# A change to a kernel

A Trainium2 kernel in raw Bass. Each change is traced through the code before it is run; then its result is given, and at the end why.

## The inputs

From the reference program:

~~~python
kernel_name = 'mk_decoder_preln_d4_seqx_r8_e8f1c8'
~~~

The reference program's inputs, by name, type and shape:

~~~text
x: float32 [4, 512, 128]
ctx_1024: float32 [4, 32, 128]
L0_attn_W_kv: float32 [128, 32]
L0_attn_g_kv: float32 [32]
L0_attn_W_kdec: float32 [32, 128]
L0_attn_W_vdec: float32 [32, 128]
L0_attn_W_q: float32 [128, 64]
L0_attn_W_qdec: float32 [64, 128]
L0_attn_W_krope: float32 [128, 512]
L0_attn_W_qrope: float32 [64, 512]
L0_attn_W_o: float32 [128, 128]
L0_xattn_Wq: float32 [128, 128]
L0_xattn_bq: float32 [128]
L0_xattn_Wk: float32 [128, 128]
L0_xattn_bk: float32 [128]
L0_xattn_Wv: float32 [128, 128]
L0_xattn_bv: float32 [128]
L0_xattn_Wo: float32 [128, 128]
L0_xattn_bo: float32 [128]
L0_ffn_rms_weight: float32 [128]
L0_ffn_gate_w: float32 [8, 128]
L0_ffn_w1: float32 [8, 448, 128]
L0_ffn_w2: float32 [8, 128, 448]
L0_ffn_w3: float32 [8, 448, 128]
L1_attn_Wq: float32 [128, 128]
L1_attn_Wk: float32 [128, 128]
L1_attn_Wv: float32 [128, 128]
L1_attn_Wo: float32 [128, 128]
L1_xattn_Wq: float32 [128, 128]
L1_xattn_bq: float32 [128]
L1_xattn_Wk: float32 [128, 128]
L1_xattn_bk: float32 [128]
L1_xattn_Wv: float32 [128, 128]
L1_xattn_bv: float32 [128]
L1_xattn_Wo: float32 [128, 128]
L1_xattn_bo: float32 [128]
L1_ffn_gate_w: float32 [128, 64]
L1_ffn_shared_gate_w: float32 [128, 1]
L1_ffn_shared_gate_up_w: float32 [128, 512]
L1_ffn_shared_down_w: float32 [256, 128]
L1_ffn_expert_gate_up_w: float32 [64, 128, 128]
L1_ffn_expert_down_w: float32 [64, 64, 128]
L2_attn_w_q: float32 [128, 128]
L2_attn_w_k: float32 [128, 128]
L2_attn_w_v: float32 [128, 128]
L2_attn_w_o: float32 [128, 128]
L2_attn_rel_emb: float32 [65, 8]
L2_ffn_gate_w: float32 [128, 8]
L2_ffn_gate_b: float32 [8]
L2_ffn_w1: float32 [8, 128, 512]
L2_ffn_b1: float32 [8, 512]
L2_ffn_w2: float32 [8, 512, 128]
L2_ffn_b2: float32 [8, 128]
L2_ffn_ws1: float32 [128, 512]
L2_ffn_bs1: float32 [512]
L2_ffn_ws2: float32 [512, 128]
L2_ffn_bs2: float32 [128]
L3_attn_wq: float32 [128, 64]
L3_attn_wk: float32 [128, 64]
L3_attn_wv: float32 [128, 64]
L3_attn_fcq_w: float32 [64, 1024]
L3_attn_fcq_b: float32 [1024]
L3_attn_fck_w: float32 [64, 1024]
L3_attn_fck_b: float32 [1024]
L3_attn_fcv_w: float32 [64, 1024]
L3_attn_fcv_b: float32 [1024]
L3_attn_fco_w: float32 [1024, 128]
L3_attn_fco_b: float32 [128]
L3_xattn_Wq: float32 [128, 128]
L3_xattn_bq: float32 [128]
L3_xattn_Wk: float32 [128, 128]
L3_xattn_bk: float32 [128]
L3_xattn_Wv: float32 [128, 128]
L3_xattn_bv: float32 [128]
L3_xattn_Wo: float32 [128, 128]
L3_xattn_bo: float32 [128]
L3_ffn_router_w: float32 [16, 128]
L3_ffn_bias: float32 [16]
L3_ffn_gate_w: float32 [16, 128, 128]
L3_ffn_up_w: float32 [16, 128, 128]
L3_ffn_down_w: float32 [16, 128, 128]
L3_ffn_sh_gate_w: float32 [128, 256]
L3_ffn_sh_up_w: float32 [128, 256]
L3_ffn_sh_down_w: float32 [256, 128]
~~~

## The kernel

This version passes the check below. Parts that the changes do not touch are left out, as marked.

~~~python
import numpy as np
import concourse.bass as bass
from concourse import mybir
from contextlib import ExitStack
F32 = mybir.dt.float32
BF16 = mybir.dt.bfloat16
F32R = mybir.dt.float32r
ALU = mybir.AluOpType
ACT = mybir.ActivationFunctionType
AX = mybir.AxisListType
B, S, D, H, M = 4, 512, 128, 16, 32
T = B * S
NC = 4
NEG = -1.0e30
class Pack:
    def __init__(self):
        self.at, self.n = {}, 0
    def add(self, name, rows, cols):
        self.at[name] = (self.n, rows, cols)
        self.n += cols
def layouts():
    L = [Pack() for _ in range(4)]
# ... lines 23 to 44 left out
    for name, r, c in (("wqk", 128, 128), ("wv", 128, 128), ("fqk", 128, 1024), ("fv", 128, 512),
# ... lines 46 to 48 left out
                       ("xbq", 128, 1), ("xbk", 128, 1), ("xbv", 1, 128), ("xbo", 128, 1),
                       ("gate", 128, 16), ("bias", 128, 16)):
        p.add(name, r, c)
# ... lines 52 to 58 stand in the diff
    c = {}
    i = np.arange(128)
    c["id"] = np.eye(128)
# ... lines 62 to 72 left out
            co[j * 16 + h, j, h] = 1
    c["corr"] = co.reshape(128, 256)
    for n in (4, 8, 16):
# ... lines 76 to 81 stand in the diff
    c["eps6"] = np.full((128, 1), 1e-6)
    return c
def stack_tables():
# ... lines 85 to 88 left out
        for part in range(2):
# ... lines 90 to 118 left out
def pack_inputs(a):
    L, C = layouts()
# ... lines 121 to 123 left out
        for name, (at, r, c) in p.at.items():
# ... lines 125 to 133 left out
    res = {}
# ... lines 135 to 153 left out
    E = a["L2_attn_rel_emb"]
# ... lines 155 to 197 left out
    up = np.concatenate([a["L2_ffn_w1"].transpose(1, 0, 2).reshape(128, 32, 128), a["L2_ffn_ws1"].reshape(128, 4, 128)], 1)
    dn = np.concatenate([a["L2_ffn_w2"].reshape(32, 128, 128), a["L2_ffn_ws2"].reshape(4, 128, 128)], 0).transpose(1, 0, 2)
    res["f2"] = np.stack([up, dn], 2).reshape(128, -1)
    g = np.concatenate([a["L3_ffn_gate_w"], a["L3_ffn_sh_gate_w"].reshape(128, 2, 128).transpose(1, 0, 2)], 0)
    u = np.concatenate([a["L3_ffn_up_w"], a["L3_ffn_sh_up_w"].reshape(128, 2, 128).transpose(1, 0, 2)], 0)
# ... lines 203 to 208 stand in the diff
    res["cmask"] = np.where(i[None, :] <= i[:, None], 0.0, NEG)
    return {k: np.ascontiguousarray(x, dtype=np.float32) for k, x in res.items()}
WK = 21760
class Signal:
    def __init__(self, sem, step=1):
        self.sem, self.step, self.n, self.at = sem, step, 0, {}
    def up(self, key):
        self.n += self.step
        assert self.at.get(key, self.n) == self.n, key
        self.at[key] = self.n
        return self.sem, self.step
    def same(self, key):
        self.at[key] = self.n
    def __getitem__(self, key):
        return self.sem, self.at.get(key, 0)
    def __contains__(self, key):
        return key in self.at
def either(key, *signals):
# ... lines 227 to 230 left out
class Unwritten:
    def then_inc(self, sem, n):
        return self
class Eng:
    def __init__(self, e):
        self.e, self.seen = e, {}
    def wait_ge(self, sem, v):
        if self.e is not None and self.seen.get(sem.name, 0) < v:
            self.e.wait_ge(sem, v)
            self.seen[sem.name] = v
    def matmul(self, o, l, r, start=True, stop=True):
        return self.e.matmul(o, l, r, start=start, stop=stop) if self.e else Unwritten()
    def transpose(self, o, i, identity):
        n = i.shape[0]
        return self.e.transpose(o, i, identity[0:n, 0:n]) if self.e else Unwritten()
    def activation(self, o, i, f, bias=0.0, scale=1.0, accum=None):
        if not self.e:
            return Unwritten()
        if accum is None:
            return self.e.activation(o, i, f, bias=bias, scale=scale)
        return self.e.activation(o, i, f, bias=bias, scale=scale, accum_out=accum)
    def tt(self, o, a, b, op):
        return self.e.tensor_tensor(o, a, b, op) if self.e else Unwritten()
    def ts(self, o, a, s1, op0, s2=None, op1=None):
# ... lines 255 to 259 left out
    def stt(self, o, a, s, b, op0, op1):
        return self.e.scalar_tensor_tensor(out=o, in0=a, scalar=s, in1=b, op0=op0, op1=op1) if self.e else Unwritten()
    def copy(self, o, i):
        return self.e.tensor_copy(o, i) if self.e else Unwritten()
    def reduce(self, o, i, op, neg=False):
        return self.e.tensor_reduce(o, i, AX.X, op, negate=neg) if self.e else Unwritten()
    def add_min(self, o, a, b, low, accum):
# ... lines 267 to 272 stand in the diff
        return self.e.memset(o, v) if self.e else Unwritten()
    def max8(self, o, i):
# ... lines 275 to 279 left out
    def dma_start(self, o, i):
        return self.e.dma_start(o, i) if self.e else Unwritten()
    def drain(self):
        return self.e.drain() if self.e else Unwritten()
class Slots:
    def __init__(self, items):
        self.items, self.taken, self.of, self.before = items, [], {}, {}
    def take(self, key):
        n = len(self.taken)
        self.of[key] = self.items[n % len(self.items)]
        self.before[key] = self.taken[n - len(self.items)] if n >= len(self.items) else None
        self.taken.append(key)
        return self.of[key]
    def __getitem__(self, key):
        return self.of[key]
class Banks(Slots):
    def __init__(self, items):
        super().__init__(items)
        self.last, self.out, self.turn, self.at = [None] * len(items), [False] * len(items), 0, {}
# ... lines 299 to 304 left out
        self.of[key], self.before[key], self.last[i], self.out[i] = self.items[i], self.last[i], key, True
# ... lines 306 to 315 left out
def view(ap, *dims):
    return bass.AP(ap.tensor, ap.offset, [list(ap.ap[0])] + [list(x) for x in dims])
def R(ap):
    return ap.bitcast(F32R)
def ch(c):
    return slice(c * 512, (c + 1) * 512)
def tile(c):
    return slice(c * 128, (c + 1) * 128)
class Stage:
    def __init__(self, tag):
        self.tag = tag
    def pe(self, e):
        pass
    def act(self, e):
        pass
    def dve(self, e):
        pass
    def pool(self, e):
        pass
    def sp(self, e):
        pass
class Kit:
    def __init__(self, nc, ins, ctx):
        self.nc, self.ins, self.ctx = nc, ins, ctx
        self.L, self.C = layouts()
        L = self.L
        self.signals = {}
        self.xT = self.sb("xT_sb", T)
        self.lnT = self.sb("lnT_sb", T)
# ... lines 345 to 348 left out
        self.fw = self.sb("fw_sb", self.FN)
# ... lines 350 to 356 left out
        self.banks = ctx.enter_context(nc.psum_tensor("ps", [128, 8 * 512], F32))
        self.ps = [self.banks[:, ch(i)] for i in range(8)]
        self.areas = 0
        self.summed = self.event("summed")
        self.exped = self.event("exped")
        self.made_a = self.event("made_a")
        self.maxed = self.event("maxed")
        self.made_v = self.event("made_v")
        self.made_g = self.event("made_g")
        self.ended = self.event("ended")
        self.weights = [self.event(f"w{i}", 16) for i in range(4)]
        self.ffn = [self.event(f"f{i}", 16) for i in range(4)]
    def event(self, name, step=1):
        s = self.signals[name] = Signal(self.ctx.enter_context(self.nc.semaphore("s_" + name)), step)
# ... lines 371 to 378 stand in the diff
    def wt(self, l, name, a=0, b=None):
        at, r, c = self.L[l].at[name]
        return self.wr[l % 2][0:r, at + a:at + (c if b is None else b)]
class Area:
    def __init__(self, k, *more, parts=0):
        n, k.areas = k.areas, k.areas + 1
        self.parts, self.np, self.nr = None, 0, parts
# ... lines 386 to 394 left out
    def part(self, cols):
        self.np += cols
        assert self.np <= self.nr, self.np
        return self.parts[:, self.np - cols:self.np]
    def skip(self, n):
        self.seg[0][1] = n
    def get(self, cols, rows=128):
# ... lines 402 to 406 left out
    def ring(self, n, cols, rows=128):
        return Slots([self.get(cols, rows) for _ in range(n)])
# ... lines 409 to 411 left out
    def __init__(self, k, tag):
        super().__init__(tag)
        self.k = k
        A = Area(k)
        self.xc, self.sq, self.r = A.get(T), A.get(T), A.get(16)
    def pe(self, e):
        k, t = self.k, self.tag
        for c in range(NC):
            e.matmul(k.ps[c][:, :], k.cst("mean"), k.xT[:, ch(c)]).then_inc(*k.summed.up((t, "mean", c)))
        self.roots_pe(e)
# ... lines 422 to 430 left out
                ins = e.matmul(k.ps[c][:, tile(i)], sq[:, tile(4 * c + i)], k.cst("id"))
# ... lines 432 to 460 left out
    def __init__(self, k, tag, hT, sq, r):
        Stage.__init__(self, tag)
        self.k, self.hT, self.sq, self.r = k, hT, sq, r
    def pe(self, e):
        self.roots_pe(e)
    def act(self, e):
        k, t = self.k, self.tag
        for c in range(NC):
            e.activation(self.sq[:, ch(c)], k.lnT[:, ch(c)], ACT.Square).then_inc(*k.made_a.up((t, "square", c)))
        self.roots_act(e, "eps6")
# ... lines 471 to 477 left out
class Cross(Stage):
    def __init__(self, k, tag, l, masked):
        super().__init__(tag)
        self.k, self.l, self.masked = k, l, masked
        A = Area(k)
        self.kT, self.c4, self.Kb, self.Vb = A.get(128), A.get(512), A.get(2048), A.get(2048)
        self.Q, self.P, self.PT = A.ring(2, 512), A.ring(6, 512), A.ring(3, 512)
        self.O, self.st = A.ring(2, 512), A.ring(6, 64)
        ps = k.ps
        self.Sb, self.Tb, self.Ob, self.Mb = Slots([ps[0], ps[1]]), Slots([ps[2], ps[3]]), Slots([ps[4], ps[5]]), Slots([ps[6], ps[7]])
# ... lines 488 to 547 left out
                    ins = e.transpose(self.Tb[i][:, tile(c)], self.P[i][:, tile(c)], k.cst("id"))
# ... lines 549 to 584 left out
    def dve(self, e):
# ... lines 586 to 595 left out
        for what, i in self.order:
            if what == "scores":
                X, P, s = self.Sb[i][:, :], self.P[i], self.st[i]
# ... lines 599 to 609 left out
            elif what == "weights":
                P, s = self.P[i], self.st[i]
# ... lines 612 to 631 left out
        A = Area(k)
        self.Q, self.kT, self.Kb, self.Vb = A.get(4 * 544), A.get(128), A.get(2048), A.get(2048)
        self.cr, self.P = A.get(2048), [A.get(520) for _ in range(2)]
# ... lines 635 to 637 left out
        self.Mb = [k.ps[6], k.ps[7]]
# ... lines 639 to 642 left out
        Mb = self.Mb
# ... lines 644 to 756 left out
    def __init__(self, k, tag):
        super().__init__(tag)
        self.k = k
        A = Area(k)
        self.a = [A.get(512, rows=32) for _ in range(2)]
# ... lines 762 to 768 left out
            e.matmul(k.ps[2 + b % 2][:, :], k.ctxF[:, tile(b)], self.a[b % 2]).then_inc(*k.summed.up((t, "output", b)))
# ... lines 770 to 775 left out
    def dve(self, e):
        k, t = self.k, self.tag
        for b in range(B):
            e.wait_ge(*k.summed[t, "output", b])
            e.tt(k.xT[:, ch(b)], k.xT[:, ch(b)], k.ps[2 + b % 2][:, :], ALU.add).then_inc(*k.made_v.up((t, "output", b)))
# ... lines 781 to 788 left out
    def sp(self, e):
        for raw, (name, _) in zip(self.raw, self.tabs):
            e.dma_start(raw, self.k.ins[name]).then_inc(*self.picks.up("all" if name == self.tabs[-1][0] else name))
    def pool(self, e):
        k, t = self.k, self.tag
        for raw, (name, to) in zip(self.raw, self.tabs):
            e.wait_ge(*self.picks["all"])
            e.copy(R(to), raw).then_inc(*k.made_g.up((t, name)))
class Attention(Stage):
    def __init__(self, k, tag, l, nJ, nR, by_query, causal, lag):
        super().__init__(tag)
        self.k, self.l, self.nJ, self.nR, self.by_query, self.causal, self.lag = k, l, nJ, nR, by_query, causal, lag
        self.order = []
        self.obias, self.rel = None, None
    def buffers(self, A):
        ps = self.k.ps
        self.Sb, self.Tb, self.Ob, self.Mb = Slots(ps[0:3]), Slots(ps[3:5]), Slots(ps[5:6]), Banks(ps[6:8])
        self.P, self.PT, self.O = A.ring(4, 512), A.ring(5 if self.causal else 6, 512), A.ring(2, 512)
        self.wide = A.get(512)
        self.mx, self.acc = A.ring(8, 1), A.ring(3, 32)
    shared = {"wide": "scaled", "output": "added"}
# ... lines 810 to 820 left out
        def step():
            for x in list(bg):
                if next(x, bg) is bg:
                    bg.remove(x)
# ... lines 825 to 841 left out
        for _ in self.prepare(0, 0):
# ... lines 843 to 912 left out
                    ins = e.transpose(self.Tb[i][:, tile(kt)], self.P[i][:, tile(kt)], k.cst("id"))
# ... lines 914 to 936 left out
                    ins = e.matmul(X[:, tile(c)], self.wide[:, tile(c)], k.cst("id"))
# ... lines 938 to 983 left out
        ins = e.activation(o, i, ACT.Copy) if made is k.made_a else e.copy(o, i)
# ... lines 985 to 989 left out
        before = None
# ... lines 991 to 1028 left out
    def pool(self, e):
        for what, i in self.order:
            self.prepare_pool(e, what, i)
# ... lines 1032 to 1038 left out
        self.shared = self.shared | {"turn": "turn read", "sine": "sine read", "value": "value", "stack": "stack read", "near": "near",
                                     "weights": "weights", "near values": "near values", "near output": "near output"}
        A = Area(k, (k.fw, 0, k.FN), (k.wr[1], 2560, k.WR[1]), parts=11264)
# ... lines 1042 to 1044 left out
        self.tmp, self.qf, self.kf = A.get(512), A.get(512), A.get(512)
# ... lines 1046 to 1112 left out
    def pool(self, e):
        self.rel.begin_pool(e)
        super().pool(e)
# ... lines 1116 to 1155 left out
        X = self.Mb["stack", i][:, :]
        ins = e.activation(o, X, ACT.Copy) if made is k.made_a else e.copy(o, X)
# ... lines 1158 to 1240 left out
        self.R, self.PS = A.get(512), A.ring(2, 512)
# ... lines 1242 to 1246 left out
        for _ in range(7):
# ... lines 1248 to 1254 left out
    def rows(self, d, u):
        return bass.AP(d.tensor, u * 32 * 1024, [[1024, 32], [1, 1024]])
# ... lines 1257 to 1305 left out
                ins = e.transpose(X[:, tile(c)], self.PS[i][:, tile(c)], k.cst("id"))
# ... lines 1307 to 1323 left out
        X = k.stages["attn2"].Mb[what, i]
# ... lines 1325 to 1339 left out
        before = (b, qt - 2) if qt > 1 else (b - 1, qt + 2)
# ... lines 1341 to 1385 left out
        before = (b, qt - 2) if qt > 1 else (b - 1, qt + 2)
# ... lines 1387 to 1399 left out
class Turned(Stage):
# ... lines 1401 to 1410 left out
    def buffers(self, A, nO=6, nW=6):
# ... lines 1412 to 1414 left out
        self.Ob, self.Mb = Slots([k.ps[6]]), Banks([k.ps[7]])
        self.P, self.O = A.ring(nW, 1024), A.ring(nO, 512)
        self.M = A.ring(2, 512)
        self.wide, self.inv = A.get(512), A.get(16)
    shared = {"turned": "inverse", "wide": "scaled", "output": "added"}
# ... lines 1420 to 1422 left out
        steps = 4 * nP
        units = [bg + (t, p) for bg in groups for t in range(4) for p in range(nP)]
        turned = lambda m: units[m][0:2] + (self.kts[units[m][2]], units[m][3])
# ... lines 1426 to 1491 left out
        for _ in range(self.rest):
# ... lines 1493 to 1571 left out
                    ins = e.transpose(X[:, tile(c)], self.wide[:, tile(c)], k.cst("id"))
# ... lines 1573 to 1623 left out
            ins = e.transpose(X[:, tile(c)], self.O[i][:, tile(c)], self.k.cst("id"))
# ... lines 1625 to 1631 left out
        X = self.maxima_bank(i)
# ... lines 1633 to 1635 left out
            ins = e.transpose(X[:, tile(c)], self.M[i][:, tile(c)], k.cst("id"))
# ... lines 1637 to 1673 left out
    def dve(self, e):
        k, t, at = self.k, self.tag, self.at
        self.clear_dve(e)
        before = None
        for what, i in self.order:
            if what == "both":
# ... lines 1680 to 1683 left out
                M = self.M[b, g]
# ... lines 1685 to 1740 left out
    shared = Turned.shared | {"maxima": "maxima"}
    at = 24
    def stacks(self, A, nK, nQ=2):
# ... lines 1744 to 1769 left out
    def rows(self, u, h):
        return slice(64 * u[3] + 32 * h, 64 * u[3] + 32 * h + 32)
# ... lines 1772 to 1781 left out
        X = self.pair["stack", i]
# ... lines 1783 to 1791 left out
        X = self.pair["stack", i]
# ... lines 1793 to 1811 left out
    shared = Eights.shared | {"value": "value"}
    def __init__(self, k):
        super().__init__(k, "attn1", 1, 4, 2, False)
        A = Area(k, (k.fw, 0, k.FN), parts=10768)
# ... lines 1816 to 1819 left out
        self.tmp, self.f = A.ring(2, 512), A.ring(2, 512)
# ... lines 1821 to 2087 left out
class Attention3(Turned):
    shared = {"turned": "scaled", "output": "added", "narrow": "narrow", "bias": "bias", "maxima": "maxima", "queries": "queries",
              "keys": "keys", "value": "value"}
    at = 0
# ... lines 2092 to 2282 left out
    def prepare_pool(self, e, what, i):
# ... lines 2284 to 2291 left out
        if kt == 1:
# ... lines 2293 to 2295 left out
            e.tt(s, self.P[b, g, 0, 0], self.P[v], ALU.add).then_inc(*k.made_g.up((t, "sum", (b, g, 0))))
            k.made_g.same((t, "sum", (b, g, 1)))
# ... lines 2298 to 2303 stand in the diff
        self.k, self.l, self.x, self.E, self.wT = k, l, x, E, wT
        self.Mb = [k.ps[6], k.ps[7]]
# ... lines 2306 to 2310 left out
    def v3(self, s):
        return view(s, [self.E, 16], [1, self.E])
    def b3(self, s):
        return view(s, [1, 16], [0, self.E])
# ... lines 2315 to 2320 left out
    def pe(self, e):
        k, t, E = self.k, self.tag, self.E
        gate = k.wt(self.l, "gate")
# ... lines 2324 to 2338 left out
    def middle_pe(self, e):
        pass
    def dve(self, e):
        k, t, E = self.k, self.tag, self.E
# ... lines 2343 to 2357 left out
    def act(self, e):
        self.exp_act(e)
# ... lines 2360 to 2371 left out
    def norm_dve(self, e, key=None):
        st = self.st
# ... lines 2374 to 2381 left out
class Routing0(Routing):
    def __init__(self, k, A1, x, wT):
        super().__init__(k, "route0", 0, A1, x, 8, wT)
        self.t1, self.t2 = A1.get(1024), A1.get(1024)
    def choose_dve(self, e):
        self.shift_dve(e)
        e.wait_ge(*self.k.exped[self.tag, "w"])
        self.rank_dve(e, self.sel, self.w, 8, 2, self.t1, self.t2)
        self.norm_dve(e, (self.tag, "weights"))
class Routing2(Routing):
    def __init__(self, k, A1, x, wT):
        super().__init__(k, "route2", 2, A1, x, 8, wT)
        self.t1, self.t2 = A1.get(1024), A1.get(1024)
        self.bias = k.wt(2, "gateb")
    def choose_dve(self, e):
        self.rank_dve(e, self.sel, self.lg, 8, 2, self.t1, self.t2)
        self.shift_dve(e)
# ... lines 2399 to 2410 stand in the diff
                r = self.Mb[h][:, (i - 8 * h) * 64:(i - 8 * h) * 64 + 64]
                for i2 in range(i + 1):
# ... lines 2413 to 2418 stand in the diff
        e.wait_ge(*k.exped[t, "w"])
        for i in range(16):
            self.step(e, e.max8(st[:, 32 + 8 * i:40 + 8 * i], self.w[:, i * E:i * E + E]))
        for i in range(16):
# ... lines 2423 to 2446 stand in the diff
        self.s, self.gs, self.gq, self.pm = A1.get(256), A1.get(64), A1.get(64), A1.get(64)
        self.t1, self.t2 = A1.get(4096), A1.get(4096)
    def act(self, e):
        k, t = self.k, self.tag
        e.wait_ge(*k.made_v[t, "logits"])
        e.activation(self.lg, self.lg, ACT.Sigmoid).then_inc(*k.exped.up((t, "w")))
    def choose_dve(self, e):
# ... lines 2454 to 2458 left out
        first = True
        for i in range(4):
            for j in range(i + 1, 4):
# ... lines 2462 to 2464 left out
                first = False
# ... lines 2466 to 2471 left out
        st = self.st
        self.step(e, e.tt(self.w, self.lg, self.sel, ALU.mult))
        self.step(e, e.reduce(st[:, 0:16], self.v3(self.w), ALU.add))
        self.step(e, e.ts(st[:, 0:16], st[:, 0:16], 1e-20, ALU.add))
        self.step(e, e.reciprocal(st[:, 16:32], st[:, 0:16]))
# ... lines 2477 to 2486 stand in the diff
        self.S, self.F = A.ring(4, 512), A.ring(3, 512)
        self.H, self.A = A.parting(3, 768), A.parting(4, 1024)
# ... lines 2489 to 2510 left out
    def three(self, e, o, u, i, hi, lo, start, stop):
        h = self.H[u]
        wh, wl = R(h[:, i * 128:i * 128 + 128]), R(h[:, 384 + i * 128:384 + i * 128 + 128])
# ... lines 2514 to 2516 left out
    def pe(self, e):
        k, t, n = self.k, self.tag, len(self.units)
        for what, u, c in self.order:
# ... lines 2520 to 2529 left out
            elif what == "down":
                a = self.A[uc]
                e.wait_ge(*k.made_v[t, "parts", uc])
                self.three(e, k.ps[c][:, :], u, self.w - 1, a[:, 0:512], a[:, 512:1024], u == 0, u == n - 1 and self.l != 2
                           ).then_inc(*k.summed.up((t, "down", u, c)))
        if self.l == 2:
            for c in range(NC):
                e.wait_ge(*k.made_v["route2", "rows", c])
                e.matmul(k.ps[c][:, :], k.wt(2, "b2"), self.wT[0:8, ch(c)], start=False).then_inc(*k.summed.up((t, "end", c)))
    def act(self, e):
        k, t = self.k, self.tag
        for what, u, c in self.order:
            uc = (u, c)
            if what == "part":
                e.wait_ge(*k.ffn[self.l]["in"])
# ... lines 2545 to 2551 stand in the diff
                    e.wait_ge(*k.made_v[t, "product", self.S.before[uc]])
                else:
                    e.wait_ge(*k.made_v[t, "parts", self.S.before[uc]])
                b = 0.0 if self.bias is None else k.wt(self.l, self.bias, u, u + 1)
                e.activation(self.S[uc], self.G[uc][:, :], self.fn, bias=b).then_inc(*k.made_a.up((t, "hidden", uc)))
            elif what == "parts":
# ... lines 2558 to 2562 left out
                else:
                    e.wait_ge(*k.made_a[t, "hidden", uc])
                if self.A.before[uc] is not None:
                    e.wait_ge(*k.summed[(t, "down") + self.A.before[uc]])
                e.activation(R(self.A[uc][:, 0:512]), f, ACT.Copy).then_inc(*k.made_a.up((t, "parts", uc)))
    def dve(self, e):
        k, t = self.k, self.tag
        for what, u, c in self.order:
            uc = (u, c)
# ... lines 2572 to 2578 stand in the diff
                    e.wait_ge(*k.made_g[t, "weighed", uc])
                else:
                    e.wait_ge(*k.made_a[t, "hidden", uc])
                e.wait_ge(*k.summed[t, "up", u, c])
                e.wait_ge(*k.made_v[t, "parts", self.F.before[uc]])
                e.tt(self.F[uc], self.S[uc], self.U[uc][:, :], ALU.mult).then_inc(*k.made_v.up((t, "product", uc)))
            elif what == "parts":
                f = (self.F if self.gated else self.S)[uc]
                e.wait_ge(*k.made_a[t, "parts", uc])
                e.tt(R(self.A[uc][:, 512:1024]), f, self.A[uc][:, 0:512], ALU.subtract).then_inc(*k.made_v.up((t, "parts", uc)))
        n = len(self.units)
        for c in range(NC):
# ... lines 2591 to 2597 left out
            if self.l == 0:
                e.wait_ge(*k.made_v[t, "output", c])
                e.tt(x, x, k.lnT[:, ch(c)], ALU.add).then_inc(*k.made_v.up((t, "sum", c)))
    def pool(self, e):
        k, t = self.k, self.tag
        for what, u, c in self.order:
            if what == "up" and self.units[u][0] is not None:
                e.wait_ge(*k.made_a[t, "hidden", (u, c)])
                e.wait_ge(*self.spread[self.W.taken.index(u) % 2][u])
                s = self.S[u, c]
# ... lines 2608 to 2616 stand in the diff
                e.wait_ge(*k.made_g[t, "weighed", (self.W.before[u], NC - 1)])
            c = 128 // len(rows)
            for i, r in enumerate(rows):
                e.dma_start(self.W[u][i * c:i * c + c, :], bass.AP(self.scr.tensor, r * T, [[0, c], [1, T]])
                            ).then_inc(*self.spread[n % 2].up(u if i == len(rows) - 1 else (u, i)))
class Parts(Stage):
    def __init__(self, k, X):
        super().__init__("parts" + X.tag)
        self.k, self.X = k, X
    def act(self, e):
        X = self.X
        for c in range(NC):
            e.activation(R(X.xh[:, ch(c)]), X.x[:, ch(c)], ACT.Copy).then_inc(*self.k.made_a.up((self.tag, c)))
    def dve(self, e):
        X = self.X
        for c in range(NC):
            e.wait_ge(*self.k.made_a[self.tag, c])
            e.tt(R(X.xl[:, ch(c)]), X.x[:, ch(c)], X.xh[:, ch(c)], ALU.subtract)
class Store(Stage):
    def __init__(self, k, routing, scr, stored):
# ... lines 2637 to 2654 stand in the diff
        before.append(RootMean(k, "root_mean", hT, sq, A1.get(16)))
        r = Routing0(k, A1, hT, wT)
        units = []
        for p in range(4):
# ... lines 2659 to 2668 stand in the diff
        r = Routing2(k, A1, k.lnT, wT)
        units = [([u // 4], 0) for u in range(32)] + [(None, 0)] * 4
        X = Experts(k, 2, A, k.lnT, units, scr, stored, ACT.Gelu, False, "b1")
        X.wT = wT
    else:
        wT = A1.get(T, 16)
        r = Routing3(k, A1, k.lnT, wT)
        units = [([e], 0) for e in range(16)] + [(None, 0)] * 2
# ... lines 2677 to 2681 left out
    def __init__(self, k):
        super().__init__("shared")
        self.k = k
    def dve(self, e):
        k = self.k
        for o, i in ((k.cmb, k.cm[:, :]), (k.idb, k.cst("id")), (k.trib, k.cst("tri")), (k.oneb, k.cst("ones"))):
            e.copy(o[:, :], i)
def build(nc, ins, out, dbg=None):
    ctx = ExitStack()
    k = Kit(nc, ins, ctx)
    stored = k.event("stored", 16)
# ... lines 2693 to 2696 left out
    parts = [[Shared(k), a0.picks, a0], [Norm(k, "norm_cross0"), Cross(k, "cross0", 0, True)], ffn_stages(k, 0),
# ... lines 2698 to 2721 left out
    def pe(e):
        through(e, lambda s, e: s.pe(e))
    def act(e):
        through(e, lambda s, e: s.act(e))
    def dve(e):
        through(e, lambda s, e: s.dve(e))
    def pool(e):
        through(e, lambda s, e: s.pool(e))
    def sp(e):
# ... lines 2731 to 2759 left out
    with nc.Block() as block:
        @block.tensor
        def _(e):
            pe(Eng(e))
        @block.scalar
        def _(e):
            act(Eng(e))
        @block.vector
        def _(e):
            dve(Eng(e))
        @block.gpsimd
        def _(e):
            pool(Eng(e))
        @block.sync
        def _(e):
# ... lines 2775 to 2787 left out
~~~

## The check

Each version is built for the chip and then run in the instruction-level simulator with its race detector on. The run must end, and the outputs must be finite and agree with the reference within bounds. A version can fail by a data race, a semaphore race, a deadlock, NaN or inf, wrong values, a read of memory that it has not written, or a refusal by the build. The simulator fills memory that was never written with NaN and refuses most reads of bytes that still belong to an earlier tile. The race detector takes semaphore waits and drains, with what follows from them, as order. Queue order serves between TensorE's matmuls and transposes, except in the row-tile case below; on another engine it does not order a compute instruction's write after an earlier compute instruction's read, whatever the distance. It also counts as data races, when nothing orders them, two engines on one PSUM bank and 32-partition quadrant, reads included; two matmuls from different row tiles of one tiling mode into one bank and quadrant; and two Pool instructions in which different Q7 cores both read or both write the same 16 partitions, the cores being counted from each operand's start partition. A wait on an engine's compute instruction covers its earlier compute instructions. Most reads of SBUF or PSUM bytes last written under another tensor's name are refused, padding included.

## Change 1, to the kernel above

~~~diff
--- before.py
+++ after.py
@@ -52,7 +52,7 @@
     C = Pack()
     for name, r, c in (("id", 128, 128), ("mean", 128, 128), ("tri", 128, 128), ("ones", 128, 128),
                        ("hmask", 128, 16), ("vmask", 128, 512), ("corr", 128, 256),
-                       ("lt4", 128, 16), ("lt8", 128, 64), ("lt16", 128, 256), ("vm2", 128, 128), ("jmask", 128, 4), ("mrow", 128, 1), ("eps5", 128, 1), ("eps6", 128, 1)):
+                       ("lt4", 128, 16), ("lt8", 128, 64), ("lt16", 128, 256), ("vm2", 128, 128), ("jmask", 128, 4), ("place", 128, 1), ("mrow", 128, 1), ("eps5", 128, 1), ("eps6", 128, 1)):
         C.add(name, r, c)
     return L, C
 def constants():
@@ -76,6 +76,7 @@
         k = np.arange(n)
         c[f"lt{n}"] = np.broadcast_to(((k[None, :] < k[:, None]) * 1.0).reshape(1, n * n), (128, n * n))
     c["vm2"] = (i[:, None] % 16 == i[None, :] // 8) * 1.0
+    c["place"] = (i % 64 + 1.0)[:, None]
     c["jmask"] = (i[:, None] // 32 == np.arange(4)[None, :]) * 1.0
     c["mrow"] = ((i % 32 == 24) | (i % 32 == 25))[:, None] * 1.0
     c["eps5"] = np.full((128, 1), 1e-5)
@@ -203,6 +204,8 @@
     d = np.concatenate([a["L3_ffn_down_w"], a["L3_ffn_sh_down_w"].reshape(2, 128, 128)], 0)
     res["f3"] = np.stack([g, u, d], 0).transpose(2, 1, 0, 3).reshape(128, -1)
     res["nat"] = stack_tables()
+    code = np.arange(1, T + 1)
+    res["code"] = np.stack([code, 1 / code])
     res["xT"] = a["x"].reshape(T, D).T
     res["ctxF"] = a["ctx_1024"].transpose(1, 0, 2).reshape(M, B * D)
     res["ctxT"] = a["ctx_1024"].reshape(B * M, D).T
@@ -267,6 +270,14 @@
         if not self.e:
             return Unwritten()
         return self.e.tensor_tensor_reduce(o, a, b, 1.0, low, ALU.add, ALU.min, accum)
+    def match(self, o, a, s, b, accum):
+        if not self.e:
+            return Unwritten()
+        return self.e.scalar_tensor_tensor(out=o, in0=a, scalar=s, in1=b, op0=ALU.is_equal, op1=ALU.mult, accum_out=accum)
+    def gather(self, o, table, at):
+        if not self.e:
+            return Unwritten()
+        return self.e.indirect_dma_start(o, None, table, bass.IndirectOffsetOnAxis(at, 0))
     def reciprocal(self, o, i):
         return self.e.reciprocal(o, i) if self.e else Unwritten()
     def memset(self, o, v):
@@ -371,8 +382,8 @@
         return s
     def sb(self, name, cols, dt=F32, rows=128):
         return self.ctx.enter_context(self.nc.sbuf_tensor(name, [rows, cols], dt))
-    def dram(self, name, shape):
-        return self.nc.dram_tensor("scr_" + name, shape, F32).ap()
+    def dram(self, name, shape, dt=F32):
+        return self.nc.dram_tensor("scr_" + name, shape, dt).ap()
     def cst(self, name):
         at, r, c = self.C.at[name]
         return self.wc[0:r, at:at + c]
@@ -2298,6 +2309,208 @@
         else:
             e.wait_ge(*k.made_g[t, "sum", (b, g, kt - 1)])
             e.tt(s, s, self.P[v], ALU.add).then_inc(*k.made_g.up((t, "sum", (b, g, kt))))
+class Sparse(Stage):
+    N = 32
+    def __init__(self, k, tab, pos, stored):
+        super().__init__("sparse")
+        self.k, self.tab, self.pos, self.stored = k, tab, pos, stored
+        C, P = 5 * T, 768
+        A = Area(k, parts=C + 3 * P + 3 * 3 * 256)
+        ring = lambda n, cols: [A.part(cols) for _ in range(n)]
+        self.C, self.H = ring(5, T), ring(3, P)
+        self.X, self.F, self.Y = ring(3, 256), ring(3, 256), ring(3, 256)
+        self.inverse = A.get(T)
+        self.B = [self.inverse[:, 1024 * i:1024 * i + 1024].bitcast(BF16) for i in range(2)]
+        self.code = A.get(T)
+        self.G = [A.get(192) for _ in range(4)]
+        self.S, self.Z = [A.get(128) for _ in range(3)], [A.get(128) for _ in range(3)]
+        self.acc = [A.get(2) for _ in range(4)]
+        self.at = [A.get(1).bitcast(mybir.dt.uint32) for _ in range(4)]
+        self.w = [A.get(1) for _ in range(4)]
+        self.tmp = A.get(1024)
+        self.coded = Each(k, "coded", ("in", "inverse"))
+        self.spread = [k.event(f"places{i}", 16) for i in range(2)]
+        self.fetched = [k.event(f"fetched{i}", 16) for i in range(4)]
+    def bank(self, a):
+        return self.k.ps[4 + a][:, 0:128]
+    def steps(self):
+        return range(self.N + 5)
+    def due(self, p):
+        return 0 <= p < self.N
+    def pe(self, e):
+        for n in self.steps():
+            if self.due(n - 2):
+                self.turn_pe(e, n - 2)
+            if self.due(n - 4):
+                self.add_pe(e, n - 4, 0)
+            if self.due(n - 3):
+                self.down_pe(e, n - 3)
+            if self.due(n - 2):
+                self.up_pe(e, n - 2)
+            if self.due(n - 4):
+                self.add_pe(e, n - 4, 1)
+    def turn_pe(self, e, p):
+        k, t = self.k, self.tag
+        e.wait_ge(*self.fetched[p % 4][p])
+        e.wait_ge(*k.made_v[t, "token parts", p - 1])
+        e.transpose(self.bank(0), self.G[p % 4][:, 0:128], k.cst("id")).then_inc(*k.summed.up((t, "turned", p)))
+    def three(self, e, o, ah, al, bh, bl):
+        e.matmul(o, ah, bh, stop=False)
+        e.matmul(o, ah, bl, start=False, stop=False)
+        return e.matmul(o, al, bh, start=False)
+    def weights(self, p, i):
+        h = self.H[p % 3]
+        return R(h[:, tile(i)]), R(h[:, 384 + i * 128:512 + i * 128])
+    def up_pe(self, e, p):
+        k, t = self.k, self.tag
+        x = self.X[p % 3]
+        e.wait_ge(*k.made_g[t, "weights", p])
+        e.wait_ge(*k.made_v[t, "token parts", p])
+        e.wait_ge(*k.made_a[t, "gate", p - 1, 1])
+        for i, name in enumerate(("gate", "up")):
+            if i:
+                e.wait_ge(*k.made_v[t, "hidden", p - 1])
+            wh, wl = self.weights(p, i)
+            self.three(e, self.bank(1 + i), wh, wl, R(x[:, 0:128]), R(x[:, 128:256])).then_inc(*k.summed.up((t, name, p)))
+    def down_pe(self, e, p):
+        k, t = self.k, self.tag
+        f = self.F[p % 3]
+        wh, wl = self.weights(p, 2)
+        e.wait_ge(*k.made_v[t, "hidden parts", p])
+        e.wait_ge(*k.made_v[t, "output parts", p - 1])
+        self.three(e, self.bank(3), R(f[:, 0:128]), R(f[:, 128:256]), wh, wl).then_inc(*k.summed.up((t, "down", p)))
+    def add_pe(self, e, p, i):
+        k, t = self.k, self.tag
+        e.wait_ge(*k.made_v[t, "output parts", p])
+        for c in range(NC):
+            ins = e.matmul(k.ps[c][:, :], R(self.Y[p % 3][:, tile(i)]), R(self.C[p % 5][:, ch(c)]),
+                           start=p == 0 and i == 0, stop=p == self.N - 1 and i == 1)
+        ins.then_inc(*k.summed.up((t, "added", p, i)))
+    def act(self, e):
+        k, t = self.k, self.tag
+        for n in self.steps():
+            if self.due(n - 3):
+                p = n - 3
+                e.wait_ge(*k.made_v[t, "hidden", p])
+                e.wait_ge(*k.summed[t, "down", p - 3])
+                e.activation(R(self.F[p % 3][:, 0:128]), self.Z[p % 3], ACT.Copy).then_inc(*k.made_a.up((t, "hidden parts", p)))
+            if self.due(n - 2):
+                p = n - 2
+                e.wait_ge(*k.summed[t, "turned", p])
+                e.wait_ge(*k.summed[t, "up", p - 3])
+                e.activation(R(self.X[p % 3][:, 0:128]), self.bank(0), ACT.Copy).then_inc(*k.made_a.up((t, "token parts", p)))
+            if self.due(n - 1):
+                p = n - 1
+                e.wait_ge(*k.ffn[1]["in"])
+                e.wait_ge(*k.summed[t, "down", p - 3])
+                e.activation(R(self.H[p % 3][:, 0:384]), k.fw[:, p * 384:p * 384 + 384], ACT.Copy
+                             ).then_inc(*k.made_a.up((t, "weights", p)))
+            if self.due(n - 3):
+                p = n - 3
+                e.wait_ge(*k.summed[t, "down", p])
+                e.wait_ge(*k.made_g[t, "weight", p])
+                e.wait_ge(*k.summed[t, "added", p - 3, 1])
+                e.activation(R(self.Y[p % 3][:, 0:128]), self.bank(3), ACT.Copy, scale=self.w[p % 4]
+                             ).then_inc(*k.made_a.up((t, "output parts", p)))
+            if self.due(n - 2):
+                p = n - 2
+                e.wait_ge(*k.summed[t, "gate", p])
+                e.wait_ge(*k.made_v[t, "hidden", p - 3])
+                e.wait_ge(*k.made_v[t, "apart", p % 3])
+                for h in range(2):
+                    r = slice(64 * h, 64 * h + 64)
+                    e.activation(self.S[p % 3][r, r], self.bank(1)[r, r], ACT.Silu).then_inc(*k.made_a.up((t, "gate", p, h)))
+    def match_dve(self, e, p, h):
+        k, t = self.k, self.tag
+        e.wait_ge(*self.spread[p % 2][p])
+        e.wait_ge(*self.coded["in"])
+        e.wait_ge(*k.summed[t, "added", p - 5, 1])
+        c = slice(1024 * h, 1024 * h + 1024)
+        e.match(R(self.C[p % 5][:, c]), self.B[p % 2][:, c], k.cst("place"), self.code[:, c], self.acc[p % 4][:, h:h + 1]
+                ).then_inc(*k.made_v.up((t, "matched", p, h)))
+    def dve(self, e):
+        k, t = self.k, self.tag
+        for i in range(3):
+            e.memset(self.S[i], 0.0).then_inc(*k.made_v.up((t, "apart", i)))
+        for n in self.steps():
+            if self.due(n - 2):
+                p = n - 2
+                x = self.X[p % 3]
+                e.wait_ge(*k.made_a[t, "token parts", p])
+                e.tt(R(x[:, 128:256]), self.bank(0), x[:, 0:128], ALU.subtract).then_inc(*k.made_v.up((t, "token parts", p)))
+            if self.due(n - 3):
+                p = n - 3
+                f = self.F[p % 3]
+                e.wait_ge(*k.made_a[t, "hidden parts", p])
+                e.tt(R(f[:, 128:256]), self.Z[p % 3], f[:, 0:128], ALU.subtract).then_inc(*k.made_v.up((t, "hidden parts", p)))
+            if self.due(n):
+                self.match_dve(e, n, 0)
+            if self.due(n - 3):
+                p = n - 3
+                y = self.Y[p % 3]
+                e.wait_ge(*k.made_a[t, "output parts", p])
+                e.stt(R(y[:, 128:256]), self.bank(3), self.w[p % 4], y[:, 0:128], ALU.mult, ALU.subtract
+                      ).then_inc(*k.made_v.up((t, "output parts", p)))
+            if self.due(n):
+                self.match_dve(e, n, 1)
+                e.wait_ge(*k.made_v[t, "matched", n, 1])
+                e.wait_ge(*self.fetched[n % 4][n - 4])
+                a = self.acc[n % 4]
+                e.tt(self.at[n % 4], a[:, 0:1], a[:, 1:2], ALU.add).then_inc(*k.made_v.up((t, "token", n)))
+            if self.due(n - 2):
+                p = n - 2
+                e.wait_ge(*k.summed[t, "up", p])
+                e.wait_ge(*k.made_a[t, "gate", p, 1])
+                e.wait_ge(*k.made_a[t, "hidden parts", p - 3])
+                e.tt(self.Z[p % 3], self.S[p % 3], self.bank(2), ALU.mult).then_inc(*k.made_v.up((t, "hidden", p)))
+        e.wait_ge(*k.summed[t, "added", self.N - 1, 1])
+        e.wait_ge(*self.coded["inverse"])
+        for c in range(NC):
+            x, y = k.xT[:, ch(c)], self.tmp[:, ch(c % 2)]
+            e.wait_ge(*k.made_v[t, "sum", c - 2])
+            e.tt(y, k.ps[c][:, :], self.inverse[:, ch(c)], ALU.mult).then_inc(*k.made_v.up((t, "divided", c)))
+            e.wait_ge(*k.made_v[t, "divided", c])
+            e.tt(x, x, y, ALU.add).then_inc(*k.made_v.up((t, "sum", c)))
+    def pool(self, e):
+        k, t = self.k, self.tag
+        for n in self.steps():
+            if self.due(n - 1):
+                p = n - 1
+                h = self.H[p % 3]
+                e.wait_ge(*k.made_a[t, "weights", p])
+                e.tt(R(h[:, 384:768]), k.fw[:, p * 384:p * 384 + 384], h[:, 0:384], ALU.subtract
+                     ).then_inc(*k.made_g.up((t, "weights", p)))
+            if self.due(n - 2):
+                p = n - 2
+                g, w = self.G[p % 4], self.w[p % 4]
+                e.wait_ge(*self.fetched[p % 4][p])
+                e.wait_ge(*k.made_v[t, "output parts", p - 4])
+                e.wait_ge(*k.made_g[t, "weights", min(p + 1, self.N - 1)])
+                e.copy(w[0:64, :], g[0:64, 128 + 2 * p:129 + 2 * p]).then_inc(*k.made_g.up((t, "half weight", p)))
+                e.wait_ge(*k.made_g[t, "half weight", p])
+                e.copy(w[64:128, :], g[64:128, 129 + 2 * p:130 + 2 * p]).then_inc(*k.made_g.up((t, "weight", p)))
+                e.wait_ge(*k.made_g[t, "weight", p])
+            if self.due(n):
+                e.wait_ge(*self.stored["none"])
+                e.wait_ge(*self.stored["table"])
+                e.wait_ge(*self.stored["weights"])
+                e.wait_ge(*k.made_v[t, "token", n])
+                e.wait_ge(*k.summed[t, "turned", n - 4])
+                e.wait_ge(*k.made_g[t, "weight", n - 4])
+                e.gather(self.G[n % 4], self.tab, self.at[n % 4]).then_inc(*self.fetched[n % 4].up(n))
+    def sp(self, e):
+        k, t = self.k, self.tag
+        code = k.ins["code"]
+        e.dma_start(self.code, bass.AP(code.tensor, 0, [[0, 128], [1, T]])).then_inc(*self.coded.up("in"))
+        e.wait_ge(*self.stored["places"])
+        for p in range(self.N):
+            if p > 1:
+                e.wait_ge(*k.made_v[t, "matched", p - 2, 1])
+            for h in range(2):
+                e.dma_start(self.B[p % 2][64 * h:64 * h + 64, :], bass.AP(self.pos.tensor, (2 * p + h) * T, [[0, 64], [1, T]])
+                            ).then_inc(*self.spread[p % 2].up(p if h else (p, 0)))
+        e.wait_ge(*k.made_v[t, "matched", self.N - 1, 1])
+        e.dma_start(self.inverse, bass.AP(code.tensor, T, [[0, 128], [1, T]])).then_inc(*self.coded.up("inverse"))
 class Routing(Stage):
     def __init__(self, k, tag, l, A1, x, E, wT):
         super().__init__(tag)
@@ -2399,12 +2612,25 @@
         e.wait_ge(*self.k.exped[self.tag, "w"])
         self.norm_dve(e, (self.tag, "weights"))
 class Routing1(Routing):
-    def __init__(self, k, A1, x, wT, sg):
-        super().__init__(k, "route1", 1, A1, x, 64, wT)
-        self.er, self.sg = A1.get(1024), sg
+    def __init__(self, k, A1, places, sg):
+        super().__init__(k, "route1", 1, A1, k.lnT, 64, None)
+        self.er, self.sg, self.places = A1.get(1024), sg, places
         self.mbf = A1.get(512).bitcast(BF16)
-    def middle_pe(self, e):
-        k, t = self.k, self.tag
+        self.rows, self.none = A1.get(16 * 192), A1.get(192, 1)
+    def pe(self, e):
+        k, t, E = self.k, self.tag, self.E
+        gate = k.wt(1, "gate")
+        for n in range(2):
+            for i in range(8):
+                ins = e.matmul(self.Mb[n][:, i * E:i * E + E], k.lnT[:, tile(8 * n + i)], gate)
+            ins.then_inc(*k.summed.up((t, "logits", n)))
+        for c in range(NC):
+            for i in range(4):
+                ins = e.transpose(k.ps[c][:, tile(i)], k.lnT[:, tile(4 * c + i)], k.cst("id"))
+            ins.then_inc(*k.summed.up((t, "tokens", c)))
+        for c in range(NC):
+            e.wait_ge(*k.made_a[t, "shared", c - 2])
+            e.matmul(k.ps[4 + c % 2][0:1, :], k.wt(1, "sgate"), k.lnT[:, ch(c)]).then_inc(*k.summed.up((t, "shared", c)))
         e.wait_ge(*k.made_v[t, "mask"])
         for h in range(2):
             for i in range(8 * h, 8 * h + 8):
@@ -2413,6 +2639,12 @@
                     ins = e.matmul(r, k.oneb[:, :] if i2 < i else k.trib[:, :], self.mbf[:, i2 * 64:i2 * 64 + 64],
                                    start=i2 == 0, stop=i2 == i)
             ins.then_inc(*k.summed.up((t, "places", h)))
+        for c in range(NC):
+            e.wait_ge(*k.made_a[t, "tokens", c])
+            e.wait_ge(*k.made_v[t, "taken", c // 2])
+            for i in range(4):
+                ins = e.transpose(k.ps[c][0:64, tile(i)], self.er[:, (4 * c + i) * E:(4 * c + i) * E + E], k.cst("id"))
+            ins.then_inc(*k.summed.up((t, "rows", c)))
     def choose_dve(self, e):
         k, t, st, E = self.k, self.tag, self.st, 64
         self.shift_dve(e)
@@ -2423,24 +2655,65 @@
             self.step(e, e.match_replace(self.er[:, i * E:i * E + E], st[:, 32 + 8 * i:40 + 8 * i], self.w[:, i * E:i * E + E], -1.0))
         self.step(e, e.tt(self.sel, self.er, self.w, ALU.not_equal))
         self.step(e, e.copy(self.mbf, self.sel), (t, "mask"))
-        self.norm_dve(e)
         for h in range(2):
+            c = ch(h)
             e.wait_ge(*k.summed[t, "places", h])
-            self.step(e, e.ts(self.sel[:, h * 512:h * 512 + 512], self.Mb[h][:, :], 64.5, ALU.is_lt))
-        self.step(e, e.tt(self.w, self.w, self.sel, ALU.mult), (t, "weights"))
-    def pe(self, e):
-        super().pe(e)
+            self.step(e, e.stt(self.lg[:, c], self.Mb[h][:, :], 64.5, self.sel[:, c], ALU.is_lt, ALU.mult))
+            self.step(e, e.tt(self.er[:, c], self.lg[:, c], self.Mb[h][:, :], ALU.mult), (t, "taken", h))
+        self.step(e, e.tt(self.w, self.w, self.sel, ALU.mult))
+        self.step(e, e.reduce(st[:, 16:32], self.v3(self.w), ALU.add))
+        self.step(e, e.reciprocal(st[:, 16:32], st[:, 16:32]))
+        self.step(e, e.tt(view(self.rows[:, 128:], [192, 16], [1, E]), self.v3(self.w), self.b3(st[:, 16:32]), ALU.mult),
+                  (t, "weights"))
+    def dve(self, e):
+        k, t, E = self.k, self.tag, self.E
+        self.steps = 0
+        for n in range(2):
+            e.wait_ge(*k.summed[t, "logits", n])
+            self.step(e, e.copy(self.lg[:, ch(n)], self.Mb[n][:, :]), (t, "logits", n))
+        self.choose_dve(e)
+    def act(self, e):
         k, t = self.k, self.tag
         for c in range(NC):
-            e.wait_ge(*k.made_v[t, "rows", 2 + c % 2])
-            e.wait_ge(*k.made_a[t, "shared", c - 2])
-            e.matmul(self.Mb[c % 2][0:1, :], k.wt(1, "sgate"), k.lnT[:, ch(c)]).then_inc(*k.summed.up((t, "shared", c)))
-    def act(self, e):
+            e.wait_ge(*k.summed[t, "tokens", c])
+            e.activation(view(self.rows[:, 768 * c:], [192, 4], [1, 128]), view(k.ps[c][:, :], [128, 4], [1, 128]), ACT.Copy
+                         ).then_inc(*k.made_a.up((t, "tokens", c)))
         self.exp_act(e)
-        k, t = self.k, self.tag
         for c in range(NC):
             e.wait_ge(*k.summed[t, "shared", c])
-            e.activation(self.sg[:, ch(c)], self.Mb[c % 2][0:1, :], ACT.Sigmoid).then_inc(*k.made_a.up((t, "shared", c)))
+            e.activation(self.sg[:, ch(c)], k.ps[4 + c % 2][0:1, :], ACT.Sigmoid).then_inc(*k.made_a.up((t, "shared", c)))
+        for c in range(NC):
+            e.wait_ge(*k.summed[t, "rows", c])
+            e.activation(self.places[:, ch(c)], k.ps[c][0:64, :], ACT.Copy).then_inc(*k.made_a.up((t, "rows", c)))
+    def pool(self, e):
+        e.memset(self.none, 0.0).then_inc(*self.k.made_g.up((self.tag, "no token")))
+class Each:
+    def __init__(self, k, tag, names):
+        self.of = {n: k.event(f"{tag}_{n}", 16) for n in names}
+    def up(self, name):
+        return self.of[name].up(name)
+    def __getitem__(self, name):
+        return self.of[name][name]
+class Store1(Stage):
+    def __init__(self, k, r, scr, pos, tab, stored):
+        super().__init__("route1s")
+        self.k, self.r, self.scr, self.pos, self.tab, self.stored = k, r, scr, pos, tab, stored
+    def act(self, e):
+        e.wait_ge(*self.stored["places"])
+        e.wait_ge(*self.stored["weights"])
+    def sp(self, e):
+        k, r, t = self.k, self.r, self.r.tag
+        rows = lambda a, n: bass.AP(self.tab.tensor, 192 + a, [[192, 128], [192 * 128, 16], [1, n]])
+        e.wait_ge(*k.made_a[t, "tokens", NC - 1])
+        e.wait_ge(*k.made_g[t, "no token"])
+        e.dma_start(self.tab[0:1, :], r.none).then_inc(*self.stored.up("none"))
+        e.dma_start(rows(0, 128), view(r.rows, [192, 16], [1, 128])).then_inc(*self.stored.up("table"))
+        e.wait_ge(*k.made_a[t, "shared", NC - 1])
+        e.dma_start(self.scr[64:65, :], r.sg).then_inc(*self.stored.up("shared"))
+        e.wait_ge(*k.made_a[t, "rows", NC - 1])
+        e.dma_start(self.pos[:, :], r.places).then_inc(*self.stored.up("places"))
+        e.wait_ge(*k.made_v[t, "weights"])
+        e.dma_start(rows(128, 64), view(r.rows[:, 128:], [192, 16], [1, 64])).then_inc(*self.stored.up("weights"))
 class Routing3(Routing):
     def __init__(self, k, A1, x, wT):
         super().__init__(k, "route3", 3, A1, x, 16, wT)
@@ -2477,10 +2750,11 @@
         self.step(e, e.tt(self.v3(self.w), self.v3(self.w), self.b3(st[:, 16:32]), ALU.mult))
         self.step(e, e.ts(self.w, self.w, 2.5, ALU.mult), (t, "weights"))
 class Experts(Stage):
-    def __init__(self, k, l, A, x, units, scr, stored, fn, gated, bias=None):
+    def __init__(self, k, l, A, x, units, scr, stored, fn, gated, bias=None, first=0):
         super().__init__(f"experts{l}")
         self.k, self.l, self.x, self.units, self.scr, self.stored = k, l, x, units, scr, stored
         self.fn, self.gated, self.bias = fn, gated, bias
+        self.first = first
         self.w = 3 if gated else 2
         self.W = A.ring(2, T)
         self.spread = [k.event(f"spread{l}_{i}", 16) for i in range(2)]
@@ -2545,7 +2819,7 @@
                 if self.H.before[u] is not None:
                     e.wait_ge(*k.summed[t, "down", self.H.before[u], NC - 1])
                 m = self.w * 128
-                e.activation(R(self.H[u][:, 0:m]), k.fw[:, u * m:u * m + m], ACT.Copy).then_inc(*k.made_a.up((t, "part", u)))
+                e.activation(R(self.H[u][:, 0:m]), k.fw[:, (self.first + u) * m:(self.first + u) * m + m], ACT.Copy).then_inc(*k.made_a.up((t, "part", u)))
             elif what == "up":
                 e.wait_ge(*k.summed[t, "gate", u, c])
                 if self.gated:
@@ -2572,7 +2846,7 @@
             if what == "part":
                 m = self.w * 128
                 e.wait_ge(*k.made_a[t, "part", u])
-                e.tt(R(self.H[u][:, 384:384 + m]), k.fw[:, u * m:u * m + m], self.H[u][:, 0:m], ALU.subtract
+                e.tt(R(self.H[u][:, 384:384 + m]), k.fw[:, (self.first + u) * m:(self.first + u) * m + m], self.H[u][:, 0:m], ALU.subtract
                      ).then_inc(*k.made_v.up((t, "part", u)))
             elif what == "up" and self.gated:
                 if self.units[u][0] is not None:
@@ -2608,9 +2882,7 @@
                 e.tt(s, s, self.W[u][:, ch(c)], ALU.mult).then_inc(*k.made_g.up((t, "weighed", (u, c))))
     def sp(self, e):
         k, t = self.k, self.tag
-        e.wait_ge(*self.stored["rows"])
-        if self.l == 1:
-            e.wait_ge(*self.stored["shared"])
+        e.wait_ge(*self.stored["shared" if self.l == 1 else "rows"])
         for n, u in enumerate(self.W.taken):
             rows = self.units[u][0]
             if self.W.before[u] is not None:
@@ -2637,18 +2909,15 @@
         super().__init__(routing.tag + "s")
         self.k, self.routing, self.scr, self.stored = k, routing, scr, stored
     def act(self, e):
-        e.wait_ge(*self.stored["shared" if self.routing.l == 1 else "rows"])
+        e.wait_ge(*self.stored["rows"])
     def sp(self, e):
         k, r = self.k, self.routing
         r.store_sp(e, self.scr, self.stored, r.E)
-        if r.l == 1:
-            e.wait_ge(*k.made_a[r.tag, "shared", NC - 1])
-            e.dma_start(self.scr[64:65, :], r.sg).then_inc(*self.stored.up("shared"))
 def ffn_stages(k, l):
     EPARTS = 2 * T + 3 * 768 + 4 * 1024
     before = [Norm(k, f"norm_ffn{l}")]
     A, A1 = Area(k, parts=EPARTS), Area(k, parts=0 if l == 3 else EPARTS)
-    stored = k.event(f"stored{l}", 16)
+    stored = Each(k, "stored1", ("none", "table", "shared", "places", "weights")) if l == 1 else k.event(f"stored{l}", 16)
     scr = k.dram(f"w{l}", [65 if l == 1 else 16, T])
     if l == 0:
         hT, sq, wT = A1.get(T), A1.get(T), A1.get(T, 8)
@@ -2659,10 +2928,11 @@
             units += [([2 * p], 0)] * 3 + [([2 * p, 2 * p + 1], 0)] + [([2 * p + 1], 0)] * 3
         X = Experts(k, 0, A, hT, units, scr, stored, ACT.Silu, True)
     elif l == 1:
-        wT, sg = A1.get(T, 64), A1.get(T, 1)
-        r = Routing1(k, A1, k.lnT, wT, sg)
-        units = [([2 * p, 2 * p + 1], 0) for p in range(32)] + [([64], 0)] * 2
-        X = Experts(k, 1, A, k.lnT, units, scr, stored, ACT.Silu, True)
+        places, sg = A1.get(T // 2, 64).bitcast(BF16), A1.get(T, 1)
+        tab, pos = k.dram("table", [T + 1, 192]), k.dram("places", [64, T], BF16)
+        r = Routing1(k, A1, places, sg)
+        X = Experts(k, 1, A, k.lnT, [([64], 0)] * 2, scr, stored, ACT.Silu, True, first=32)
+        return before + [Parts(k, X), r, Store1(k, r, scr, pos, tab, stored), X, Sparse(k, tab, pos, stored)]
     elif l == 2:
         wT = A.get(T, 8)
         A1.skip(T)
~~~

### Trace

1. The hunks in order.
   - `layouts`/`constants`: adds the `place` column, value `i % 64 + 1`.
   - `pack_inputs`: adds input `code`, `[2, 2048]`, holding 1..2048 and the inverses.
   - `Eng`: adds `match` (accumulating `scalar_tensor_tensor`) and `gather` (indirect DMA). `dram` gains a dtype.
   - New `Sparse`: one `Area` with 14848 part columns, banks ps[0..7], semaphores `coded` (2), `places` (2), `fetched` (4).
   - `Routing1`: own `pe`/`dve`/`act`/`pool`; new buffers `rows` (3072), `none` (192), `places`.
   - `Each`, `Store1`: five separate semaphores none/table/shared/places/weights, five DMAs on SP.
   - `Experts`: `first` offset into `fw`; `sp` waits on `shared` for layer 1.
   - `Store`, `ffn_stages`: layer 1 runs Parts, Routing1, Store1, Experts (two units), Sparse.

2. Values of the new inputs. `match` gives `(B == place) * code`; its sum is the token's code, or 0 with no match. Row 0 of `tab` is `none`, and row code sits at `192 + ...`, so offset 192 puts token 0 in row 1. Index range is 0..2048 against T + 1 = 2049 rows: in bounds. Places reach 64, exact in bf16. The scatter adds y times code and the end multiplies by 1/code. The arithmetic is sound.

3. Routing weights. `w*sel` is summed over the eight choices before the capacity cut and then divided. The capacity cut lives in `er = lg * place`, so a dropped token has place 0 and matches nothing. `rows(128, 64)` stores the weights, and G column `128 + 2p` is expert 2p. The meaning is kept.

4. Routing1 PSUM. Logits go to ps[6], ps[7]; `places` matmuls overwrite them after `made_v "mask"`, issued after the logits copies. Tokens use ps[0..3]; the `rows` transposes wait `made_a "tokens", c` and `made_v "taken", c // 2`. For c=1 the er columns are 256..511, inside half 0. `shared` alternates ps[4], ps[5] with a wait on c-2. ACT's exp needs only logits and the shift, so no cycle shows in the printed lines.

5. Sparse deadlock by hand. n=0: SP loads B[0], DVE matches, `token 0`, Pool gathers 0. n=2: PE turns 0 after `fetched 0`; ACT and DVE make `token parts 0`; PE `up 0` needs `made_g weights 0`, made at Pool's step 1. n=3: ACT `hidden parts 0` needs DVE `hidden 0` from step 2; PE `down 0` follows; Pool made `weight 0` at step 2. Middle n=10: gather 10 needs `token 10`, `turned 6`, `weight 6`, all earlier. n=36: only `add 32`, which is not due. No circle.

6. Ring reuse. Is Z[p%3] overwritten while DVE's own `hidden parts p-3` reads it? The write waits `summed "up", p`; PE issued `down p-1` before it, which waits `made_v "hidden parts", p-1`, so the read is done. acc[p%4]: DVE waited `matched n-1, 1`, which covers `token n-4`. H: `down p-3` follows `up p-3`. `at` waits `fetched n-4`; G waits `turned` and `weight`; w waits `output parts p-4`. Each closes on a quoted wait.

7. PSUM in Sparse. Banks 4..7 each pass PE, then one reader (or ACT, then DVE through `made_a`), then PE: bank(0) through `token parts p-1`, bank(3) through `output parts p-1`, bank(1) through `gate p-1, 1`, bank(2) through `hidden p-1`. ps[0..3] have one `start` at p=0, i=0, so the accumulated bits stay set until the end.

8. B and inverse share bytes. The inverse DMA waits `matched 31, 1`, after which both B halves are read. `spread` counts two DMAs per p, and DVE waits for the full total; the p+2 pair is issued after `matched p`. No early fill.

9. Space. Sparse: 14848 + 2·2048 + 768 + 768 + 16 + 1024 = 21520. A1: 10496 + 1024 + 2048 + 3072 + 1024 + 512 + 3072 + 192 + st (at least 160) = 21600. Against `WK = 21760` both fit if that is the area's width and st is at most 320; `Area` and st's size are left out.

10. Do Areas alias? `wT = A.get(T, 8)` followed by `A1.skip(T)` only makes sense if A and A1 start at the same bytes. Two regions of 21760 columns would be 174080 bytes, and xT, lnT (16384) and fw (at least 34·384·4 = 52224) would pass the usable 208 KiB. So one region serves all stages, and Sparse reuses Routing1's bytes.

11. Who ends the reads of `r.rows` and `r.none`? `Store1.sp` issues none, table, shared, places, weights. `Store1.act` waits only `places` and `weights`; `Experts.sp` waits `shared`. `table` and `none` are first waited in `Sparse.pool`, in front of gather 0. Formerly a single cumulative semaphore covered every earlier store.

12. What overwrites `rows` first? With parts at the end, Sparse's parts begin at 21760 − 14848 = 6912, so C[0] is 6912..8959 and C[1] 8960..11007; `rows` lies near 7840..10911. With parts at the start, `code` and G fall on it instead. `match_dve(0)` writes C[0] after `spread[0]`, `coded["in"]` and a zero wait on `added`. SP's `code` DMA has no printed wait at all. Neither follows a wait on `table`.

13. Does waiting on `weights` or `places` prove `table` done? All are SP DMAs, but the Trainium skill's DMA page says completion is not FIFO per issuing engine; only a DMA's own full count shows that it finished. Stage changes are in omitted lines, yet engine-end signals could add only what the engines waited for, and no engine waits `table` before Sparse's Pool. The pair (table DMA read, C[0] or `code` write) is unordered in printed lines.

14. Remaining places. The final `tmp` waits `sum c-2`, and `divided` precedes the add. The `fw` reload for later layers is in omitted lines.

15. Weighing. Arithmetic, banks and rings hold. The one open place is the store of `table` (and `none`) out of Routing1's area, not waited for before Sparse writes the same bytes. The forecast is a data race there, softened by the unseen Area layout and by how strictly same-queue DMAs are ordered.

Verdict before the run: it fails with a data race (chance of passing: 47 in 100).

### Result

The version failed with a data race.

~~~text
RaceCondition: Serialization hazard (Pool instruction with Q7 core 4 reading SBUF partitions 64-79 then Pool instruction with Q7 core 0 reading SBUF partitions 64-79): the earlier instruction completes at semaphore $145 >= 16 and engine Pool has only waited for $145 >= 0 when the current instruction issues; two Q7 cores both reading, or both writing, the same 16 SBUF partitions at the same time can corrupt data and hang the Pool engine (seen on trn2 hardware). Make the Pool engine wait for the earlier instruction's completion before it issues the current one.
Earlier instruction:
I-29071 :  PL DMACopy out=[dt.float32@work20_set+4288:[[6912, 128], [1, 192]]] in=[dt.float32@scr_table_set:[[192, 2049], [1, 192]], dt.uint32@work20_set+5641:[[6912, 128], [1, 1]], R[Pool_last_index_29069]] queue=qPoolDynamic mode=Copy oob_is_err=True cce_op=AluOpType.bypass single_packet=False ant_dge_precooked=False  update:S[s_fetched1]+=16
Current instruction:
I-29078 :  PL TensorCopy wait:S[s_made_g]>=310 out=[dt.float32@work20_set+448012:[[6912, 64], [1, 1]]] in=[dt.float32@work20_set+446593:[[6912, 64], [1, 1]]]  update:S[s_made_g]++1
~~~

## Trying a fix

The message names two Pool instructions that read partitions 64-79 through different Q7 cores. The earlier is `e.gather` for n = 1: it updates `s_fetched1`, and its index at column 5641 is `at[1]`. Its operands start at partition 0, so core 4 has partitions 64-79. The current one is the second weight copy for p = 0. Less 64 * 6912, its offsets are 4225, column 129 of `G[0]`, and 5644, `w[0]`. It starts at partition 64, so core 0 has partitions 64-79. Pool issues gather p + 1 one step before this copy, which waits only for `fetched` of p, hence the 0. The added `w[64:128, :]` copy sets it off. The wait must name gather p + 1. The first copy starts at partition 0, with matching cores, so the wait belongs directly before the second. The existing wait on `weight` keeps the next gather behind it.

~~~diff
--- before.py
+++ after.py
@@ -2489,4 +2489,5 @@
                 e.copy(w[0:64, :], g[0:64, 128 + 2 * p:129 + 2 * p]).then_inc(*k.made_g.up((t, "half weight", p)))
                 e.wait_ge(*k.made_g[t, "half weight", p])
+                e.wait_ge(*self.fetched[(p + 1) % 4][p + 1])
                 e.copy(w[64:128, :], g[64:128, 129 + 2 * p:130 + 2 * p]).then_inc(*k.made_g.up((t, "weight", p)))
                 e.wait_ge(*k.made_g[t, "weight", p])
~~~

Gather p + 1 has already been issued, so its completion needs nothing further from Pool and no circle arises. At p = 31 the key is absent and the wait is for 0. Each `fetched` count stays safe, since gather p + 5 is issued later by Pool itself. Space is unchanged. Step 11's table store stays unwaited, but the later 128-partition `weights` store likely follows its reads ring by ring. A hidden fault later in the run remains the main risk. Chance of passing: 73 in 100.

The patched version passed the check.

The pass confirms that gather p + 1 was the missing wait; the patched version was not run on a chip. It cures the fault, with the copies kept. Given up is, among others, the overlap of gather p + 1 with the second copy and with gather p + 2. "waits only for `fetched` of p" holds among gathers alone: `output parts`, `weights` and `half weight` are waited for too. "Step 11's table store stays unwaited" is too wide: `Sparse.pool` waits for `table` before gather 0, though the writes of `code` and `C[0]` have no printed wait for it.

## Why change 1 failed

The check counts Q7 cores from each operand's start partition, and Pool's queue order does not keep two cores off the same 16 partitions; a gather's index read counts too. The hazard is real on trn2, so a chip is at risk. Before the change, layer 1 had neither this gather nor a copy from partition 64 beside it. The `made_g` waits guard other Pool neighbours, not gather p + 1.

The trace in hindsight. The forecast named a data race, but by a wrong cause: steps 11 to 13 blame the unwaited `table` store, resting on an Area layout and stage changes that are left out. The patched version keeps those store lines and passes, so the checker raised no such race. Step 13 also leaves out that, within one ring, a later packet's write comes after an earlier packet's read. The `table` and `weights` stores both have 128 partitions outermost, so ACT's wait for `weights` likely covers the `table` reads.

Step 15 is false: "The one open place is the store of `table` (and `none`)". The copy from partition 64 beside an unfinished gather p + 1 was open, and no step lists it. Step 6 checked these rings but skipped the Pool core rule.

To carry over. When a change puts a Pool instruction beside others whose operands start at a different partition, list the Pool instructions that may still be unfinished, gathers included with their index reads. Check that a wait covers each one in which a different core reads the same 16 partitions that the new one reads, or writes the same 16 that it writes.
